# A change to a kernel

A Trainium2 kernel in raw Bass. Each change is traced through the code before it is run; then its result is given, and at the end why.

## The inputs

From the reference program:

~~~python
kernel_name = 'mk_audio_tower_d1_tok_aud1d512_r4_067c72'
~~~

The reference program's inputs, by name, type and shape:

~~~text
x: float32 [32, 40000]
L0_ffn_Wq: float32 [512, 128]
L0_ffn_bq: float32 [512]
L0_ffn_ln_g: float32 [64]
L0_ffn_ln_b: float32 [64]
L0_ffn_keys0: float32 [64, 32]
L0_ffn_keys1: float32 [64, 32]
L0_ffn_expert_down: float32 [4096, 128]
L0_ffn_expert_up: float32 [4096, 128]
~~~

## The kernel

This version passes the check below. Parts that the changes do not touch are left out, as marked.

~~~python
from contextlib import ExitStack
import numpy as np
import concourse.bass as bass
from concourse import mybir
F32 = mybir.dt.float32
BF16 = mybir.dt.bfloat16
I32 = mybir.dt.int32
U32 = mybir.dt.uint32
ALU = mybir.AluOpType
ACT = mybir.ActivationFunctionType
AX = mybir.AxisListType
D = 128
B, LEN = 32, 40000
NF = LEN // D + 1
TAIL = LEN - (NF - 1) * D
PAIRS = B // 2
PT = 2 * NF
NT = 5
START = [0, 128, 256, 384, PT - 128]
NTILES = PAIRS * NT
CH = [(0, 128), (128, 128), (256, NF - 256)]
H, QD, HALF, KEYS, TOP = 8, 64, 32, 64, 16
CAND = [(0, 1, 16, 0), (1, 1, 8, 16), (2, 2, 5, 24), (4, 4, 3, 34), (8, 8, 1, 46)]
NC = 54
NC8 = 38
FOLD = [(slice(34, 38), 0, 12), (slice(38, 42), 0, 8), (slice(42, 46), 0, 4), (slice(50, 54), 0, 4),
        (slice(46, 50), 1, 4), (slice(32, 34), 1, 12)]
NX, NY = 32, 4
NS = 4
NG, NQ = 4, 32
PICKED = -1000.0
SHIFT = 64.0
BASE = 768.0
RSQRT_MAGIC = float(0x5F3759DF)
RING = [0, 1, 0, 1, 2]
F_USES = [
# ... lines 37 to 39 left out
READ = {"VAR": ("stat_full", 1, 1), "ST0": ("stdT_full", 2, 1), "ST1": ("stdT_full", 2, 2)}
# ... lines 41 to 50 left out
def ring_use(k, t):
    return 2 * k + t // 2 if t < NT - 1 else k
def after(eng, sem, value):
    if isinstance(value, int) and value <= 0:
        return
    eng.wait_ge(sem, value)
def exists(k, t, lag):
    return not isinstance(k, int) or 0 <= NT * k + t - lag < NTILES
def build(nc, x, Wq, bq, ln_g, ln_b, keys0, keys1, down, up, ident_d, dct_d, indc_d, sel_d, row8_d, sel3_d, out):
    h2_dram = nc.dram_tensor("h2_scratch", [B * NF, D], F32).ap()
    out_rows = out.rearrange("b f d -> (b f) d")
    ctx = ExitStack()
    with ctx:
        def sb(name, shape, dt=F32):
            return ctx.enter_context(nc.sbuf_tensor(name, shape, dt))
        def pb(name, shape):
            return ctx.enter_context(nc.psum_tensor(name, shape, F32))
        def sem(name):
            return ctx.enter_context(nc.semaphore(name))
        ident = sb("ident", [128, 128])
        dct = sb("dct", [128, D + 1])
# ... lines 72 to 78 left out
        c15 = sb("c15", [128, 80])
        WcT = sb("WcT", [128, 512])
        WK = sb("WK", [128, 1024])
        bKs = sb("bKs", [81, 1024], BF16)
        WB = sb("WB", [128, 16])
# ... lines 84 to 93 left out
        kxh = sb("kxh", [64, 2])
        ky = sb("ky", [64, 2])
        ka = sb("ka", [64, 2])
        KB = sb("KB", [128, 256])
        DT = sb("DT", [128, 128])
        upR = sb("upR", [128, NY, D])
        xin = sb("xin", [128, 2, 3, D])
        xT = sb("xT", [128, PT])
        hcs = sb("hcs", [128, 2, 3, D + 1])
        xns = sb("xns", [128, 2, 3, D + 1])
        xnT = xT
        E = sb("E", [128, 2, 3, NF])
# ... lines 106 to 160 left out
        WD = sb("WD", [128, 3, 3 * NY, NQ])
        ws = sb("ws", [128, NY, NQ])
        GL = sb("GL", [128, NY, NT, NQ])
        G = sb("G", [128, NY, NQ])
# ... lines 165 to 169 left out
        wq_in = spare[:, 0:512].rearrange("p (c d) -> p c d", c=4)
        bqB = spare[:, 512:1024]
        gbq = spare[:, 1024:1536]
        kp = spare[0:64, 1536:2048].rearrange("p (c d) -> p c d", c=4)
# ... lines 174 to 176 left out
        down_in = spare[:, 3584:3712]
# ... lines 178 to 182 left out
        sel3 = spare1[0:9, 2560:2803]
# ... lines 184 to 191 left out
        SC = pb("SC", [128, 1024])
        U = pb("U", [128, 512])
        EB = pb("EB", [128, 512])
        STE = EB[:, 0:256]
        QB = [pb(f"QB{i}", [128, 512]) for i in range(2)]
        FO = QB[1][:, 384:512]
        FB = [pb(f"FB{i}", [128, 512]) for i in range(2)]
        names = """loaded zeroed wqT_full bmean_full wmean_full wcT_full bqc_in_full gbq_full bm_half bqT_full kss_part
            kseed_full knewton kn_full kbT_full dT_full weights_ready x_full xT_copied ss1_full sv1 seed1_full
            newton1 xn_full xnT_copied e_full rden_full h2c_full ss2_full sv2 seed2_full newton2 h2_full
            hid_full hidTn_full sq_full v3_full seed3_full newton3 std_full stdT_full hidT_full
            inner_full gelu_full gl_full hcs_full scores_full sraw_full eb_full
            rn_steps halves_full vs_full cs_full idxf_full ci_full c2_full zexp_full m_full wexp_full zs_full
            rz_full wz_full y_full st_full w1_full rest1_full w2_full rest2_full w3_full his_full lo_full
# ... lines 206 to 212 left out
        f_full = [sem("f0_full"), sem("f1_full")]
        def f_use(name):
            bank = 0 if name in F_USES[0] else 1
            return bank, F_USES[bank].index(name)
        def f_claim(eng, name, j):
            b, i = f_use(name)
            what, per, at = READ[F_USES[b][i - 1]]
            after(eng, s[what], per * (j if i else j - 1) + at)
            return FB[b]
        def f_wait(eng, name, j):
            b, i = f_use(name)
            eng.wait_ge(f_full[b], len(F_USES[b]) * j + i + 1)
            return FB[b]
        def drive(eng, slot, front, late):
            for t in range(-1, NT):
                for p in range(4):
                    front(0, t, p)
                    late(t, p)
            front(1, -1, 2)
            front(1, -1, 3)
            slot(-1, NT - 1, 1)
            slot(-1, NT - 1, 2)
            slot(-1, NT - 1, 3)
            def pair(k, fronts):
                for t in range(NT):
                    for p in range(4):
                        slot(k, t, p)
                        if fronts > 0:
                            front(k + 1, t, p)
                        if fronts > 1 and t == NT - 1 and p >= 2:
                            front(k + 2, -1, p)
            for k in range(PAIRS):
                pair(k, min(2, PAIRS - 1 - k))
            for t in range(NT):
                for p in range(4):
                    slot(PAIRS, t, p)
        block = ctx.enter_context(nc.Block())
        @block.sync
        def _(sp):
            for i in range(3):
                sp.sem_inc(out_stored[i], 16)
            loads = [(ident[:], ident_d), (dct[:], dct_d), (sel3[:], sel3_d),
                     (indc[:], indc_d.rearrange("p (c h) -> p c h", h=24)), (sel[:], sel_d), (row8[:], row8_d),
                     (gcol[0:64, :], ln_g.unsqueeze(1)), (gcol[64:128, :], ln_g.unsqueeze(1)),
                     (wq_in[:], Wq.rearrange("(c p) d -> p c d", p=128)),
                     (bqB[:], bq.unsqueeze(0).to_broadcast([128, 512])),
                     (gB[:], ln_g.unsqueeze(0).to_broadcast([128, QD])),
                     (bB[:], ln_b.unsqueeze(0).to_broadcast([128, QD])),
                     (kin[:, 0, :], keys0), (kin[:, 1, :], keys1), (down_in[:], down[0:128, :])]
            loads += [(upR[32 * g:32 * g + 32, :, :], up[0:128, :].rearrange("(x y) d -> x y d", y=NY))
                      for g in range(NG)]
            for dst, src in loads:
                sp.dma_start(dst, src).then_inc(s["loaded"], 16)
            def load_x(j):
                if isinstance(j, int) and j == 0:
                    sp.wait_ge(s["zeroed"], 1)
                else:
                    sp.wait_ge(f_full[1], len(F_USES[1]) * (j - 1) + 1)
                for b in range(2):
                    clip = x[bass.ds(2 * j + b, 1), :]
                    sp.dma_start(xin[:, b, 0:2, :], clip[:, 0:256 * D].rearrange("o (c p d) -> (o p) c d", c=2, d=D)
                                 ).then_inc(s["x_full"], 16)
                    sp.dma_start(xin[0:NF - 257, b, 2, :],
                                 clip[:, 256 * D:(NF - 1) * D].rearrange("o (p d) -> (o p) d", d=D)
                                 ).then_inc(s["x_full"], 16)
                    sp.dma_start(xin[NF - 257:NF - 256, b, 2, 0:TAIL], clip[:, (NF - 1) * D:LEN]
                                 ).then_inc(s["x_full"], 16)
            def front(j, t, p):
                if (t, p) == (2, 0):
                    if not isinstance(j, int) or j + 1 < PAIRS:
                        load_x(j + 1)
                if (t, p) in ((2, 1), (2, 2)):
                    b = p - 1
                    row = (2 * j + b) * NF
                    sp.wait_ge(s["h2_full"], 2 * j + b + 1)
                    sp.dma_start(h2_dram[bass.ds(row, 256), :].rearrange("(c p) d -> p c d", c=2),
                                 h2n[:, b, 0:2, :]).then_inc(h2_stored[b], 16)
                    sp.dma_start(h2_dram[bass.ds(row + 256, NF - 256), :],
                                 h2n[0:NF - 256, b, 2, :]).then_inc(h2_stored[b], 16)
            def slot(k, t, p):
                if p != 3:
                    return
                if exists(k, t, 5):
                    n = NT * k + t - 5
                    sp.wait_ge(s["fin_full"], n + 1)
                    row = PT * k + (START[t] - PT)
                    lead = 0 if t < NT - 1 else START[3] + 128 - START[4]
                    sp.dma_start(out_rows[bass.ds(row + lead, 128 - lead), :],
                                 ofin[lead:128, RING[t], :]).then_inc(out_stored[RING[t]], 16)
                if exists(k, t, 3):
                    n, tt = NT * k + t - 3, (t - 3) % NT
                    kk = k if t >= 3 else k - 1
                    after(sp, s["fin_full"], n - 1)
                    for b in range(2):
                        sp.wait_ge(h2_stored[b], 32 * kk + 32)
                    sp.dma_start(res[:, RING[tt], :], h2_dram[bass.ds(PT * kk + START[tt], 128), :]
                                 ).then_inc(res_full[RING[tt]], 16)
            load_x(0)
            drive(sp, slot, front, lambda t, p: None)
            for i, uses in enumerate((2 * PAIRS, 2 * PAIRS, PAIRS)):
                sp.wait_ge(out_stored[i], 16 * uses + 16)
        @block.tensor
        def _(pe):
            mm = nc.tensor.matmul
            def setup():
                pe.wait_ge(s["loaded"], 16 * 19)
                for c in range(4):
                    last = nc.tensor.transpose(U[:, 128 * c:128 * c + 128], wq_in[:, c, :], ident[:])
                last.then_inc(s["wqT_full"], 1)
                nc.tensor.transpose(QB[0][:, 0:128], down_in[:], ident[:]).then_inc(s["dT_full"], 1)
                pe.wait_ge(s["bqc_in_full"], 1)
                for c in range(4):
                    last = mm(QB[1][:, c:c + 1], bqB[0:1, 128 * c:128 * c + 128], ident[0:1, 0:1], start=True, stop=True)
                last.then_inc(s["bqT_full"], 1)
                pe.wait_ge(s["kn_full"], 4)
                for i in range(4):
                    last = nc.tensor.transpose(SC[:, 64 * i:64 * i + 64], kp[:, i, :], ident[0:64, 0:64])
                last.then_inc(s["kbT_full"], 1)
                pe.wait_ge(s["weights_ready"], 5)
            def transposes(name, j, src, rows_done):
                b = int(name[-1])
                bank = f_claim(pe, name, j)
                rows_done()
                for c, (st, n) in enumerate(CH):
                    last = nc.tensor.transpose(bank[:, st:st + n], src[0:n, b, c, 0:D], ident[0:n, 0:n])
                last.then_inc(f_full[f_use(name)[0]], 1)
            def front(j, t, p):
                if (t, p) == (-1, 3):
                    for b in range(2):
                        transposes(f"xT{b}", j, xin, lambda: pe.wait_ge(s["x_full"], 96 * j + 96))
                if (t, p) == (-1, 3):
                    for b in range(2):
                        bank = f_claim(pe, f"hc{b}", j)
                        pe.wait_ge(s["xT_copied"], 2 * j + b + 1)
                        for c, (st, n) in enumerate(CH):
# ... lines 348 to 350 left out
                if (t, p) == (0, 3):
                    for b in range(2):
                        transposes(f"xnT{b}", j, xns, lambda: pe.wait_ge(s["xn_full"], 2 * j + b + 1))
                if (t, p) in ((0, 3), (1, 0)):
                    b = t
                    for c, (st, n) in enumerate(CH):
# ... lines 357 to 359 left out
                        mm(bank[0:n, 0:NF], xnT[:, NF * b + st:NF * b + st + n], xnT[:, NF * b:NF * b + NF],
                           start=True, stop=True).then_inc(f_full[f_use(name)[0]], 1)
                if (t, p) == (1, 1):
                    for b in range(2):
# ... lines 364 to 399 left out
            def inner(k):
                pe.wait_ge(s["sraw_full"], NT * k + NT)
                for y in range(NY):
                    at = 160 * y if y < 3 else 512
                    for g in range(NG):
                        w = DT[:, y:128:NY]
                        last = mm(SC[32 * g:32 * g + 32, at:at + 160], w, hidT[:, :, NQ * g:NQ * g + NQ], start=True, stop=True)
                last.then_inc(s["inner_full"], 1)
            def scores(k1, t1):
                pe.wait_ge(s["hidT_full"], k1 + 1)
                pe.wait_ge(s["stdT_full"], 2 * k1 + 2)
                after(pe, s["sraw_full"], NT * k1 + t1)
                after(pe, s["gelu_full"], k1)
                for half in range(2):
                    cols = slice(512 * half, 512 * half + 512)
                    mm(SC[:, cols], hidT[:, t1, :], WK[:, cols], start=True, stop=False)
                    last = mm(SC[:, cols], stdT[:, t1, :], bKs[:, cols], start=False, stop=True)
                last.then_inc(s["scores_full"], 1)
            def rows(src, eye, dst, end):
                for a in range(2):
                    last = mm(dst[:, 128 * a:128 * a + 128], src[:, 16 * a:16 * a + 16, :].rearrange("p c h -> p (c h)"),
                              eye[:], start=(a == 0), stop=False, skip_group_check=True)
                for i, (cells, a, row) in enumerate(FOLD):
                    w = H * (cells.stop - cells.start)
                    last = mm(dst[8 * row:8 * row + w, 128 * a:128 * a + 128],
                              src[:, cells, :].rearrange("p c h -> p (c h)"), eye[:], start=False,
                              stop=(end and i == len(FOLD) - 1), skip_group_check=True)
                return last
            def less(buf, i):
                return mm(U[:, 0:256], minusb[:], wp[:, buf, i, :], start=False, stop=(i == 1), skip_group_check=True)
            def slot(k, t, p):
                n = NT * k + t
                if p == 0 and t == NT - 1 and exists(k, 0, 0):
                    inner(k)
                if p == 1 and exists(k, t, -1):
                    k1, t1 = (k, t + 1) if t < NT - 1 else (k + 1, 0)
                    scores(k1, t1)
                if p == 1 and exists(k, t, 3):
                    pe.wait_ge(s["w1_full"], n - 2)
                    less(RING[(t - 3) % NT], 0).then_inc(s["rest1_full"], 1)
                if p == 2 and exists(k, t, 3):
                    pe.wait_ge(s["w2_full"], n - 2)
                    less(RING[(t - 3) % NT], 1).then_inc(s["rest2_full"], 1)
                if p == 3 and exists(k, t, 5):
                    after(pe, s["wd_full"], 4 * (n - 4) + 2 if exists(k, t, 4) else 4 * NTILES)
                    pe.wait_ge(s["gd_full"], n - 4)
                    pe.wait_ge(res_full[RING[t]], 16 * ring_use(k - 1, t) + 16)
                    for y in range(NY):
                        mm(FO, Gd[:, y, :], upR[:, y, :], start=(y == 0), stop=False)
                    mm(FO, ident[:], res[:, RING[t], :], start=False, stop=True).then_inc(s["fo_full"], 1)
                if exists(k, t, 4):
                    buf = RING[(t - 4) % NT]
                    if p == 0:
                        pe.wait_ge(s["alpha_full"], n - 3)
                        pe.wait_ge(s["bw_full"], n - 3)
                    bank = QB[p % 2]
                    after(pe, s["wd_full"], 4 * (n - 4) + p - 1)
                    bwv = bw[:, buf, :, :].rearrange("p s (a g q) -> p s a g q", a=2, g=NG)
                    for u in range(8):
                        for a in range(2):
                            last = mm(bank[:, 48 * u:48 * u + 48], alpha[:, buf, a, :, 8 * p + u],
                                      bwv[:, :, a, :, 8 * p + u], start=(a == 0), stop=(a == 1))
                    last.then_inc(s["quads_full"], 1)
                if p == 3 and exists(k, t, 2):
                    after(pe, s["lo_full"], n - 2)
                    pe.wait_ge(s["y_full"], n - 1)
                    rows(Ye, identb, STE, True).then_inc(s["eb_full"], 1)
                    after(pe, s["w3_full"], n - 2)
                    rows(Yw, ident, U[:, 0:256], False).then_inc(s["st_full"], 1)
            def late(t, p):
                if (t, p) == (-1, 2):
                    for c in range(4):
                        nc.tensor.transpose(U[:, 128 * c:128 * c + 128], WgT[:, 128 * c:128 * c + 128], ident[:])
                    for c in range(4):
                        last = nc.tensor.transpose(EB[:, 9 * c:9 * c + 9], Bm[:, 128 * c:128 * c + 128], ident[0:9, 0:9])
                    last.then_inc(s["wgn_psum"], 1)
                if (t, p) == (0, 2):
                    pe.wait_ge(s["wgn_full"], 1)
                    for c in range(4):
                        mm(SC[:, 256 * c:256 * c + 256], WgN[:, c, :], KB[:], start=True, stop=True)
                    for c in range(4):
                        last = mm(QB[c // 2][0:9, 256 * (c % 2):256 * (c % 2) + 256], BmT[:, c, :], KB[:],
                                  start=True, stop=True)
                    last.then_inc(s["wk_psum"], 1)
                if (t, p) == (1, 2):
                    pe.wait_ge(s["wk_full"], 1)
                    pe.wait_ge(s["bk_steps"], 8)
                    pe.wait_ge(s["identb_full"], 3)
                    for half in range(2):
                        for i in range(3):
                            last = mm(SC[0:81, 512 * half:512 * half + 512], sel3b[:, i, :],
                                      bk[:, i, 512 * half:512 * half + 512], start=(i == 0), stop=(i == 2))
                    last.then_inc(s["bks_psum"], 1)
                if (t, p) == (4, 3):
                    pe.wait_ge(s["bks_full"], 1)
            setup()
            drive(pe, slot, front, late)
        @block.scalar
        def _(act):
            A = nc.scalar.activation
            def setup():
                act.wait_ge(s["kbT_full"], 1)
                A(KB[:], SC[:, 0:256], ACT.Copy).then_inc(s["weights_ready"], 1)
                act.wait_ge(s["dT_full"], 1)
                A(DT[:], QB[0][:, 0:128], ACT.Copy).then_inc(s["weights_ready"], 1)
                act.wait_ge(s["bqT_full"], 1)
                A(bqc[:], QB[1][:, 0:4], ACT.Copy).then_inc(s["weights_ready"], 1)
                A(identb[:], ident[:], ACT.Copy).then_inc(s["identb_full"], 1)
                A(minusb[:], ident[:], ACT.Copy, scale=-1.0).then_inc(s["identb_full"], 1)
                act.wait_ge(s["weights_ready"], 5)
                act.wait_ge(s["zeroed"], 2)
                A(sel3b[:].rearrange("p j n -> p (j n)"), sel3[:], ACT.Copy).then_inc(s["identb_full"], 1)
            def squares(dst, src, over, b, done):
                for c, (st, n) in enumerate(CH):
                    last = A(over[0:n, b, c, 0:D], src(c, n), ACT.Square, accum_out=dst[0:n, 3 * b + c:3 * b + c + 1])
                last.then_inc(done, 1)
                return last
            def front(j, t, p):
                if (t, p) == (-1, 3):
                    for b in range(2):
                        bank = f_wait(act, f"xT{b}", j)
                        A(xT[:, NF * b:NF * b + NF], bank[:, 0:NF], ACT.Copy).then_inc(s["xT_copied"], 1)
                if (t, p) == (-1, 3):
                    for b in range(2):
                        bank = f_wait(act, f"hc{b}", j)
                        squares(ss[0], lambda c, n: bank[0:n, 129 * c:129 * c + D], xns, b, s["ss1_full"])
# ... lines 526 to 583 left out
            def slot(k, t, p):
# ... lines 585 to 624 left out
                if p == 1 and exists(k, t, -1):
                    buf = RING[(t + 1) % NT]
                    act.wait_ge(s["scores_full"], n + 2)
                    after(act, s["halves_full"], n)
                    A(sraw[:, buf, :], SC[:], ACT.Copy).then_inc(s["sraw_full"], 1)
                if p == 1 and exists(k, t, 3):
                    act.wait_ge(s["rest1_full"], n - 2)
# ... lines 632 to 645 left out
                    blocks = QB[p % 2][:, 0:384].rearrange("p (u s g) -> p s u g", u=8, g=NG)
                    for g in range(NG):
                        r = slice(32 * g, 32 * g + 32)
                        last = A(WD[r, RING[(t - 4) % NT], :, 8 * p:8 * p + 8], blocks[r, :, :, g], ACT.Copy)
                    last.then_inc(s["wd_full"], 1)
            def late(t, p):
                if (t, p) == (0, 0):
                    act.wait_ge(s["wgn_psum"], 1)
                    A(WgN[:].rearrange("p c d -> p (c d)"), U[:], ACT.Copy)
                    A(BmT[:].rearrange("p c h -> p (c h)"), EB[:, 0:36], ACT.Copy).then_inc(s["wgn_full"], 1)
                if (t, p) == (1, 0):
                    act.wait_ge(s["wk_psum"], 1)
                    A(WK[:], SC[:], ACT.Copy).then_inc(s["wk_full"], 1)
                if (t, p) == (2, 0):
                    act.wait_ge(s["bks_psum"], 1)
                    A(bKs[:], SC[0:81, :], ACT.Copy).then_inc(s["bks_full"], 1)
            setup()
            drive(act, slot, front, late)
        @block.gpsimd
        def _(pool):
            tt = nc.gpsimd.tensor_tensor
            def newton(y, xh, a, c, sem_, base, end=None):
                i = 0
                for r in range(3):
                    for o, p0, p1, op in ((a, y, y, ALU.mult), (a, a, xh, ALU.mult), (a, a, c, ALU.add), (end if end is not None and r == 2 else y, y, a, ALU.mult)):
                        if i:
                            pool.wait_ge(sem_, base + i)
                        tt(o, p0, p1, op).then_inc(sem_, 1)
                        i += 1
            def setup():
                nc.gpsimd.memset(xin[:], 0.0)
                nc.gpsimd.memset(ss[0][:], 1.0)
                nc.gpsimd.memset(ss[1][:], 1.0)
                nc.gpsimd.memset(c15[:], 1.5)
                nc.gpsimd.memset(one[:], 1.0)
                nc.gpsimd.memset(kp[:], 0.0).then_inc(s["zeroed"], 1)
                nc.gpsimd.memset(xns[:], 1.0)
                nc.gpsimd.memset(stdin[:], 0.0)
                nc.gpsimd.memset(Gd[:], 0.0)
                nc.gpsimd.memset(cneg64[:], -SHIFT)
                nc.gpsimd.memset(cpick[:], PICKED + 1.0)
                for c in range(NS):
                    nc.gpsimd.memset(cdig[:, c:c + 1], BASE - float(NY * NX // NS * c))
                nc.gpsimd.memset(cquart[:], -0.75).then_inc(s["zeroed"], 1)
                pool.wait_ge(s["zeroed"], 2)
                nc.gpsimd.memset(stdin[:, :, 0, :, 8:9], 1.0)
                pool.wait_ge(s["kseed_full"], 1)
                newton(ky[:], kxh[:], ka[:], c15[0:64, 0:2], s["knewton"], 0)
            def front(j, t, p):
                if (t, p) == (0, 1):
                    pool.wait_ge(s["seed1_full"], j + 1)
                    newton(sy[0][:], sxh[0][:], sa[:, 0:6], c15[:, 0:6], s["newton1"], 12 * j)
                if (t, p) == (2, 0):
                    pool.wait_ge(s["seed2_full"], j + 1)
                    newton(sy[1][:], sxh[1][:], sa[:, 0:6], c15[:, 0:6], s["newton2"], 12 * j)
                if (t, p) == (3, 3):
                    pool.wait_ge(s["seed3_full"], j + 1)
                    newton(y3[:], xh3[:], sa[:], c15[:, 0:40], s["newton3"], 12 * j)
                    pool.wait_ge(s["newton3"], 12 * j + 12)
                    tt(std[:], v3[:], y3[:], ALU.mult).then_inc(s["std_steps"], 1)
                    def parts(i):
                        return stdin[:, :, i, :, 0:H]
                    def thrice(a):
                        return a.rearrange("p (t h) -> p t h", t=NT).unsqueeze(2).to_broadcast([128, NT, 3, H])
                    by_tile = "p (t h) -> p t h"
                    pool.wait_ge(s["std_steps"], 5 * j + 1)
                    tt(parts(0), thrice(std[:]), thrice(one[:]), ALU.mult).then_inc(s["std_steps"], 1)
                    pool.wait_ge(s["std_steps"], 5 * j + 2)
                    tt(sdr[:].rearrange(by_tile, t=NT), std[:].rearrange(by_tile, t=NT), parts(0)[:, :, 0, :],
                       ALU.subtract).then_inc(s["std_steps"], 1)
                    pool.wait_ge(s["std_steps"], 5 * j + 3)
                    tt(parts(1), thrice(sdr[:]), thrice(one[:]), ALU.mult).then_inc(s["std_steps"], 1)
                    pool.wait_ge(s["std_steps"], 5 * j + 4)
                    tt(sdr[:].rearrange(by_tile, t=NT), sdr[:].rearrange(by_tile, t=NT), parts(1)[:, :, 0, :],
                       ALU.subtract).then_inc(s["std_steps"], 1)
                    pool.wait_ge(s["std_steps"], 5 * j + 5)
                    tt(parts(2), thrice(sdr[:]), thrice(one[:]), ALU.mult).then_inc(s["std_full"], 1)
                    def halves(a):
                        return a.rearrange("p (n a) -> p n a", a=2)
                    def both(a):
                        return a.unsqueeze(2).to_broadcast([128, 40, 2])
                    tt(halves(nB[:]), halves(nB[:]), both(std[:]), ALU.mult).then_inc(s["nrm_steps"], 1)
                    tt(halves(nC[:]), both(v3[:]), C2[:].unsqueeze(1).to_broadcast([128, 40, 2]), ALU.mult
                       ).then_inc(s["nrm_steps"], 1)
                    pool.wait_ge(s["nrm_steps"], 4 * j + 2)
                    tt(nw[:], nA[:], nC[:], ALU.add).then_inc(s["nrm_steps"], 1)
                    pool.wait_ge(s["nrm_steps"], 4 * j + 3)
                    tt(n2[:], nw[:], nB[:], ALU.add).then_inc(s["nrm_steps"], 1)
            def cells(dst, v, done):
                halves = v.rearrange("p (h a) r -> p h a r", a=2)
                for i0, ni, nj, off in CAND:
                    by = "p h (j i) -> p h i j" if i0 == 4 else "p h (i j) -> p h i j"
                    o = dst[:, :, off:off + ni * nj].rearrange(by, i=ni)
                    a0 = halves[:, :, 0, i0:i0 + ni].unsqueeze(3).to_broadcast([128, H, ni, nj])
                    a1 = halves[:, :, 1, 0:nj].unsqueeze(2).to_broadcast([128, H, ni, nj])
                    last = tt(o, a0, a1, ALU.add)
                last.then_inc(done, 1)
            def slot(k, t, p):
                n = NT * k + t
                if p == 0 and exists(k, t, 5):
                    pool.wait_ge(s["wd_full"], 4 * (n - 4))
                    wd = WD[:, RING[t], :, :]
                    tt(ws[:], wd[:, 0:NY, :], wd[:, NY:2 * NY, :], ALU.add).then_inc(s["ws_steps"], 1)
                    pool.wait_ge(s["ws_steps"], 2 * (n - 5) + 1)
                    tt(ws[:], ws[:], wd[:, 2 * NY:3 * NY, :], ALU.add).then_inc(s["ws_steps"], 1)
                    pool.wait_ge(s["ws_steps"], 2 * (n - 5) + 2)
                    pool.wait_ge(s["gl_full"], k)
                    tt(G[:], ws[:], GL[:, :, t, :], ALU.mult).then_inc(s["g_full"], 1)
                if p == 0 and exists(k, t, 1):
                    buf = RING[(t - 1) % NT]
                    pool.wait_ge(s["halves_full"], n)
                    kk, t1 = (k, t - 1) if t else (k - 1, NT - 1)
                    pool.wait_ge(s["rn_steps"], 12 * kk + 12)
                    after(pool, s["cs_full"], n - 1)
                    tt(vs[:], vals[:, buf, :, :], rn[:, 16 * t1:16 * t1 + 16].unsqueeze(2).to_broadcast([128, 16, TOP]), ALU.mult
                       ).then_inc(s["vs_full"], 1)
                    pool.wait_ge(s["vs_full"], n)
                    after(pool, s["wexp_full"], n - 2)
                    cells(cs[:, buf, :, :], vs[:], s["cs_full"])
                if p == 0 and t == 0 and exists(k, t, 0):
                    pool.wait_ge(s["seed4_full"], k + 1)
                    newton(y4[:], xh4[:], na[:], c15[:], s["rn_steps"], 12 * k, rn[:])
                if p == 1 and exists(k, t, 1):
                    buf = RING[(t - 1) % NT]
                    if exists(k, t, 3):
                        pool.wait_ge(s["beta_full"], n - 2)
                    pool.wait_ge(s["idxf_full"], n)
                    cells(ci[:, buf, :, :], idxf[:], s["ci_full"])
                if p == 2 and exists(k, t, 2):
                    buf = RING[(t - 2) % NT]
                    pool.wait_ge(s["rz_full"], n - 1)
                    pool.wait_ge(s["wexp_full"], n - 1)
                    tt(wz[:], wexp[:], rz[:].unsqueeze(2).to_broadcast([128, H, NC]), ALU.mult).then_inc(s["wz_full"], 1)
                    pool.wait_ge(s["wz_full"], n - 1)
                    pool.wait_ge(s["m_full"], n - 1)
                    after(pool, s["st_full"], n - 2)
                    for Y, src in ((Yw, wz[:]), (Ye, ci[:, buf, :, :])):
                        last = tt(Y[:].rearrange("p c h -> p h c"), src, m[:], ALU.mult)
                    last.then_inc(s["y_full"], 1)
                if p == 3 and exists(k, t, 3):
                    buf = RING[(t - 3) % NT]
                    pool.wait_ge(s["w3_full"], n - 2)
                    pool.wait_ge(s["beta_full"], n - 2)
                    after(pool, s["quads_full"], 4 * (n - 4))
                    for i in range(3):
                        last = tt(bw[:, buf, NY * i:NY * i + NY, :], beta[:, buf, :, :],
                                  wp[:, buf, i, :].unsqueeze(1).to_broadcast([128, NY, 256]), ALU.mult)
                    last.then_inc(s["bw_full"], 1)
            setup()
            drive(pool, slot, front, lambda t, p: None)
        @block.vector
        def _(dve):
            V = nc.vector
            def seed(x_, xh, y, done):
                V.tensor_scalar(xh, x_, -0.5, None, ALU.mult)
                V.tensor_scalar(y.bitcast(I32), x_.bitcast(I32), -0.5, RSQRT_MAGIC, ALU.mult, ALU.add).then_inc(done, 1)
            def heads(ap, n=QD):
                return ap.rearrange("p (h q) -> p h q", q=n)
            def setup():
                dve.wait_ge(s["loaded"], 16 * 19)
                dve.wait_ge(s["zeroed"], 1)
                V.tensor_tensor(ksq[:], kin[:], kin[:], ALU.mult).then_inc(s["kss_part"], 1)
                dve.wait_ge(s["kss_part"], 1)
                V.tensor_reduce(kss[:], ksq[:], AX.X, ALU.add).then_inc(s["kss_part"], 1)
                dve.wait_ge(s["kss_part"], 2)
                V.tensor_scalar(kss[:], kss[:], 1e-24, None, ALU.max).then_inc(s["kss_part"], 1)
                dve.wait_ge(s["kss_part"], 3)
                seed(kss[:], kxh[:], ky[:], s["kseed_full"])
                V.tensor_reduce(bmean[:], heads(bqB[:]), AX.X, ALU.add).then_inc(s["bmean_full"], 1)
                dve.wait_ge(s["bmean_full"], 1)
                V.tensor_scalar(bmean[:], bmean[:], 1.0 / QD, None, ALU.mult).then_inc(s["bmean_full"], 1)
                dve.wait_ge(s["bmean_full"], 2)
                V.tensor_tensor(heads(bqB[:]), heads(bqB[:]), bmean[:].unsqueeze(2).to_broadcast([128, H, QD]),
                                ALU.subtract).then_inc(s["bqc_in_full"], 1)
                dve.wait_ge(s["bqc_in_full"], 1)
                V.tensor_tensor(heads(gbq[:]), heads(bqB[:]), gB[:].unsqueeze(1).to_broadcast([128, H, QD]),
                                ALU.mult).then_inc(s["gbq_full"], 1)
                V.tensor_tensor(heads(bm1[:]), heads(sel[:]), bB[0:9, :].unsqueeze(1).to_broadcast([9, H, QD]),
                                ALU.mult)
                dve.wait_ge(s["gbq_full"], 1)
                V.tensor_tensor(Bm[:], row8[:], gbq[0:9, :], ALU.mult).then_inc(s["bm_half"], 1)
                dve.wait_ge(s["bm_half"], 1)
                V.tensor_tensor(Bm[:], Bm[:], bm1[:], ALU.add).then_inc(s["weights_ready"], 1)
                dve.wait_ge(s["wqT_full"], 1)
                V.tensor_reduce(wmean[:], heads(U[:]), AX.X, ALU.add).then_inc(s["wmean_full"], 1)
                dve.wait_ge(s["wmean_full"], 1)
                V.tensor_scalar(wmean[:], wmean[:], 1.0 / QD, None, ALU.mult).then_inc(s["wmean_full"], 1)
                dve.wait_ge(s["wmean_full"], 2)
                V.tensor_tensor(heads(WcT[:]), heads(U[:]), wmean[:].unsqueeze(2).to_broadcast([128, H, QD]),
                                ALU.subtract).then_inc(s["wcT_full"], 1)
                dve.wait_ge(s["wcT_full"], 1)
                V.tensor_tensor(heads(WgT[:]), heads(WcT[:]), gB[:].unsqueeze(1).to_broadcast([128, H, QD]),
                                ALU.mult).then_inc(s["weights_ready"], 1)
                dve.wait_ge(s["knewton"], 12)
                for i in range(4):
                    V.tensor_scalar(kp[:, i, 32 * i:32 * i + 32], kin[:, i % 2, :], ky[:, i % 2:i % 2 + 1], None,
                                    ALU.mult).then_inc(s["kn_full"], 1)
            def row_seed(i, j, done):
                dve.wait_ge((s["ss1_full"], s["ss2_full"])[i], 2 * j + 2)
                V.tensor_scalar(sv[i][:], ss[i][:], 1.0 / D, 1e-5, ALU.mult, ALU.add).then_inc((s["sv1"], s["sv2"])[i], 1)
                dve.wait_ge((s["sv1"], s["sv2"])[i], j + 1)
                seed(sv[i][:], sxh[i][:], sy[i][:], done)
            def front(j, t, p):
                if (t, p) == (0, 1):
                    row_seed(0, j, s["seed1_full"])
                if (t, p) == (1, 3):
                    for b in range(2):
                        bank = f_wait(dve, f"O{b}", j)
                        dve.wait_ge(s["hcs_full"], 2 * j + b + 1)
                        V.reciprocal(rden[:, 3 * b:3 * b + 2], bank[:, 128:258:129])
                        n = CH[2][1]
                        V.reciprocal(rden[0:n, 3 * b + 2:3 * b + 3], bank[0:n, 386:387]).then_inc(s["rden_full"], 1)
                        dve.wait_ge(s["rden_full"], 2 * j + b + 1)
                        for c, (st, n) in enumerate(CH):
                            last = V.scalar_tensor_tensor(out=h2c[0:n, b, c, :], in0=bank[0:n, 129 * c:129 * c + D],
                                                          scalar=rden[0:n, 3 * b + c:3 * b + c + 1], in1=hcs[0:n, b, c, 0:D],
                                                          op0=ALU.mult, op1=ALU.add)
                        last.then_inc(s["h2c_full"], 1)
                if (t, p) == (2, 1):
                    row_seed(1, j, s["seed2_full"])
                if (t, p) == (3, 3):
                    bank = f_wait(dve, "VAR", j)
                    stat = bank[:, 0:40 * NT].rearrange("p (t n) -> p t n", t=NT)
                    V.tensor_scalar(v3[:].rearrange("p (t h) -> p t h", t=NT), stat[:, :, 0:H], 1e-5, None, ALU.add
                                    ).then_inc(s["v3_full"], 1)
                    V.tensor_copy(nA[:].rearrange("p (t n) -> p t n", t=NT), stat[:, :, 8:24])
                    V.tensor_tensor(nB[:].rearrange("p (t n) -> p t n", t=NT), stat[:, :, 24:40],
                                    Bc2[:].unsqueeze(1).to_broadcast([128, NT, 16]), ALU.add).then_inc(s["stat_full"], 1)
                    dve.wait_ge(s["v3_full"], j + 1)
                    seed(v3[:], xh3[:], y3[:], s["seed3_full"])
# ... lines 876 to 962 left out
                            V.match_replace(c2[:, h, :], top[:, h, 8:16], crest[:, h, :], PICKED
                                            ).then_inc(chain if h < H - 1 else s["c2_full"], 1)
                    if exists(k, t, 0):
                        dve.wait_ge(s["top_chain"], 79)
                        dve.sem_clear(s["top_chain"])
            def late(t, p):
                if (t, p) == (0, 2):
                    step = s["wb_steps"]
                    V.tensor_tensor(heads(tmpb[:]), heads(WgT[:]), bB[:].unsqueeze(1).to_broadcast([128, H, QD]), ALU.mult
                                    ).then_inc(step, 1)
                    dve.wait_ge(step, 1)
                    V.tensor_reduce(WB[:], heads(tmpb[:], HALF), AX.X, ALU.add).then_inc(step, 1)
                    dve.wait_ge(step, 2)
                    V.tensor_scalar(WB[:], WB[:], 2.0, None, ALU.mult).then_inc(step, 1)
                    V.tensor_tensor(heads(tmpb[:]), heads(gbq[:]), bB[:].unsqueeze(1).to_broadcast([128, H, QD]), ALU.mult
                                    ).then_inc(step, 1)
                    dve.wait_ge(step, 4)
                    V.tensor_reduce(Bc2[:], heads(tmpb[:], HALF), AX.X, ALU.add).then_inc(step, 1)
                    dve.wait_ge(step, 5)
                    V.tensor_scalar(Bc2[:], Bc2[:], 2.0, None, ALU.mult)
                    V.tensor_tensor(bsq[:], bB[:], bB[:], ALU.mult).then_inc(step, 1)
                    dve.wait_ge(step, 6)
                    V.tensor_reduce(C2[:], heads(bsq[:], HALF), AX.X, ALU.add).then_inc(step, 1)
                    V.tensor_tensor(gsq[:], gcol[:], gcol[:], ALU.mult).then_inc(step, 1)
                    dve.wait_ge(step, 8)
                    V.tensor_scalar(indc[:, :, 8:24], indc[:, :, 8:24], gsq[:], None, ALU.mult).then_inc(step, 1)
                if (t, p) == (1, 0):
                    step = s["bk_steps"]
                    dve.wait_ge(s["wk_psum"], 1)
                    for half in range(2):
                        cols = slice(512 * half, 512 * half + 512)
                        src = QB[half][0:9, :]
                        V.tensor_copy(bk[:, 0, cols], src).then_inc(step, 1)
                        dve.wait_ge(step, 4 * half + 1)
                        V.tensor_tensor(bkr[:, cols], src, bk[:, 0, cols], ALU.subtract).then_inc(step, 1)
                        dve.wait_ge(step, 4 * half + 2)
                        V.tensor_copy(bk[:, 1, cols], bkr[:, cols]).then_inc(step, 1)
                        dve.wait_ge(step, 4 * half + 3)
                        V.tensor_tensor(bk[:, 2, cols], bkr[:, cols], bk[:, 1, cols], ALU.subtract).then_inc(step, 1)
            setup()
            drive(dve, slot, front, late)
def constants():
    kk = np.arange(D)[:, None].astype(np.float64)
    tt = np.arange(D)[None, :].astype(np.float64)
    basis = np.cos(np.pi * (2.0 * tt + 1.0) * kk / (2.0 * D))
    scale = np.full((D, 1), np.sqrt(2.0 / D))
    scale[0, 0] = np.sqrt(1.0 / D)
    basis = (scale * basis).astype(np.float32).astype(np.float64)
    mean = basis.mean(axis=0, keepdims=True)
    dct = np.concatenate([(basis - mean).T, mean.T], axis=1).astype(np.float32)
    rows = np.arange(128)
    indc = np.zeros((128, 4, 24), np.float32)
    for c in range(4):
        indc[rows, c, 2 * c + rows // QD] = 1.0 / QD
        indc[rows, c, 8 + 4 * c + rows // HALF] = 1.0
    sel3 = np.zeros((9, 3, 3, 3, 9), np.float32)
    for j in range(3):
        for i in range(3):
            sel3[np.arange(9), j, i, j, np.arange(9)] = 1.0
    sel = np.zeros((9, 512), np.float32)
    for h in range(H):
        sel[h, QD * h:QD * h + QD] = 1.0
    row8 = np.zeros((9, 512), np.float32)
    row8[8] = 1.0
    return {"ident": np.eye(128, dtype=np.float32), "dct": dct, "indc": indc.reshape(128, 96),
            "sel": sel, "row8": row8, "sel3": sel3.reshape(9, 243)}
_INS = ["x", "L0_ffn_Wq", "L0_ffn_bq", "L0_ffn_ln_g", "L0_ffn_ln_b", "L0_ffn_keys0", "L0_ffn_keys1",
        "L0_ffn_expert_down", "L0_ffn_expert_up"]
def kernel(**inputs):
# ... lines 1032 to 1035 left out
    for name, a in [(n, inputs[n]) for n in _INS] + list(constants().items()):
        a = np.ascontiguousarray(a)
        arrays[f"in_{name}"] = a
        args.append(nc.dram_tensor(f"in_{name}", a.shape, mybir.dt.from_np(a.dtype), kind="ExternalInput").ap())
    out = nc.dram_tensor("out_0", (B, NF, D), F32, kind="ExternalOutput").ap()
# ... lines 1041 to 1044 left out
~~~

## The check

Each version is built for the chip and then run in the instruction-level simulator with its race detector on. The run must end, and the outputs must be finite and agree with the reference within bounds. A version can fail by a data race, a semaphore race, a deadlock, NaN or inf, wrong values, a read of memory that it has not written, or a refusal by the build. The simulator fills memory that was never written with NaN and refuses most reads of bytes that still belong to an earlier tile. The race detector takes semaphore waits and drains, with what follows from them, as order. Queue order serves between TensorE's matmuls and transposes, except in the row-tile case below; on another engine it does not order a compute instruction's write after an earlier compute instruction's read, whatever the distance. It also counts as data races, when nothing orders them, two engines on one PSUM bank and 32-partition quadrant, reads included; two matmuls from different row tiles of one tiling mode into one bank and quadrant; and two Pool instructions in which different Q7 cores both read or both write the same 16 partitions, the cores being counted from each operand's start partition. A wait on an engine's compute instruction covers its earlier compute instructions. Most reads of SBUF or PSUM bytes last written under another tensor's name are refused, padding included.

## Change 1, to the kernel above

~~~diff
--- before.py
+++ after.py
@@ -196,7 +196,7 @@
         QB = [pb(f"QB{i}", [128, 512]) for i in range(2)]
         FO = QB[1][:, 384:512]
         FB = [pb(f"FB{i}", [128, 512]) for i in range(2)]
-        names = """loaded zeroed wqT_full bmean_full wmean_full wcT_full bqc_in_full gbq_full bm_half bqT_full kss_part
+        names = """loaded head_loaded xin_zeroed zeroed wqT_full bmean_full wmean_full wcT_full bqc_in_full gbq_full bm_half bqT_full kss_part
             kseed_full knewton kn_full kbT_full dT_full weights_ready x_full xT_copied ss1_full sv1 seed1_full
             newton1 xn_full xnT_copied e_full rden_full h2c_full ss2_full sv2 seed2_full newton2 h2_full
             hid_full hidTn_full sq_full v3_full seed3_full newton3 std_full stdT_full hidT_full
@@ -229,8 +229,8 @@
                     front(0, t, p)
                     late(t, p)
             front(1, -1, 2)
+            slot(-1, NT - 1, 1)
             front(1, -1, 3)
-            slot(-1, NT - 1, 1)
             slot(-1, NT - 1, 2)
             slot(-1, NT - 1, 3)
             def pair(k, fronts):
@@ -251,7 +251,7 @@
         def _(sp):
             for i in range(3):
                 sp.sem_inc(out_stored[i], 16)
-            loads = [(ident[:], ident_d), (dct[:], dct_d), (sel3[:], sel3_d),
+            loads = [(sel3[:], sel3_d),
                      (indc[:], indc_d.rearrange("p (c h) -> p c h", h=24)), (sel[:], sel_d), (row8[:], row8_d),
                      (gcol[0:64, :], ln_g.unsqueeze(1)), (gcol[64:128, :], ln_g.unsqueeze(1)),
                      (wq_in[:], Wq.rearrange("(c p) d -> p c d", p=128)),
@@ -261,11 +261,11 @@
                      (kin[:, 0, :], keys0), (kin[:, 1, :], keys1), (down_in[:], down[0:128, :])]
             loads += [(upR[32 * g:32 * g + 32, :, :], up[0:128, :].rearrange("(x y) d -> x y d", y=NY))
                       for g in range(NG)]
-            for dst, src in loads:
-                sp.dma_start(dst, src).then_inc(s["loaded"], 16)
+            for dst, src in ((ident[:], ident_d), (dct[:], dct_d)):
+                sp.dma_start(dst, src).then_inc(s["head_loaded"], 16)
             def load_x(j):
                 if isinstance(j, int) and j == 0:
-                    sp.wait_ge(s["zeroed"], 1)
+                    sp.wait_ge(s["xin_zeroed"], 1)
                 else:
                     sp.wait_ge(f_full[1], len(F_USES[1]) * (j - 1) + 1)
                 for b in range(2):
@@ -308,27 +308,14 @@
                     sp.dma_start(res[:, RING[tt], :], h2_dram[bass.ds(PT * kk + START[tt], 128), :]
                                  ).then_inc(res_full[RING[tt]], 16)
             load_x(0)
+            for dst, src in loads:
+                sp.dma_start(dst, src).then_inc(s["loaded"], 16)
             drive(sp, slot, front, lambda t, p: None)
             for i, uses in enumerate((2 * PAIRS, 2 * PAIRS, PAIRS)):
                 sp.wait_ge(out_stored[i], 16 * uses + 16)
         @block.tensor
         def _(pe):
             mm = nc.tensor.matmul
-            def setup():
-                pe.wait_ge(s["loaded"], 16 * 19)
-                for c in range(4):
-                    last = nc.tensor.transpose(U[:, 128 * c:128 * c + 128], wq_in[:, c, :], ident[:])
-                last.then_inc(s["wqT_full"], 1)
-                nc.tensor.transpose(QB[0][:, 0:128], down_in[:], ident[:]).then_inc(s["dT_full"], 1)
-                pe.wait_ge(s["bqc_in_full"], 1)
-                for c in range(4):
-                    last = mm(QB[1][:, c:c + 1], bqB[0:1, 128 * c:128 * c + 128], ident[0:1, 0:1], start=True, stop=True)
-                last.then_inc(s["bqT_full"], 1)
-                pe.wait_ge(s["kn_full"], 4)
-                for i in range(4):
-                    last = nc.tensor.transpose(SC[:, 64 * i:64 * i + 64], kp[:, i, :], ident[0:64, 0:64])
-                last.then_inc(s["kbT_full"], 1)
-                pe.wait_ge(s["weights_ready"], 5)
             def transposes(name, j, src, rows_done):
                 b = int(name[-1])
                 bank = f_claim(pe, name, j)
@@ -338,6 +325,8 @@
                 last.then_inc(f_full[f_use(name)[0]], 1)
             def front(j, t, p):
                 if (t, p) == (-1, 3):
+                    if j == 0:
+                        pe.wait_ge(s["head_loaded"], 32)
                     for b in range(2):
                         transposes(f"xT{b}", j, xin, lambda: pe.wait_ge(s["x_full"], 96 * j + 96))
                 if (t, p) == (-1, 3):
@@ -467,13 +456,29 @@
                     after(pe, s["w3_full"], n - 2)
                     rows(Yw, ident, U[:, 0:256], False).then_inc(s["st_full"], 1)
             def late(t, p):
-                if (t, p) == (-1, 2):
+                if (t, p) == (0, 2):
+                    pe.wait_ge(s["loaded"], 16 * 17)
+                    for c in range(4):
+                        last = nc.tensor.transpose(U[:, 128 * c:128 * c + 128], wq_in[:, c, :], ident[:])
+                    last.then_inc(s["wqT_full"], 1)
+                    nc.tensor.transpose(QB[0][:, 0:128], down_in[:], ident[:]).then_inc(s["dT_full"], 1)
+                if (t, p) == (1, 2):
+                    pe.wait_ge(s["bqc_in_full"], 1)
+                    for c in range(4):
+                        last = mm(QB[1][:, c:c + 1], bqB[0:1, 128 * c:128 * c + 128], ident[0:1, 0:1], start=True, stop=True)
+                    last.then_inc(s["bqT_full"], 1)
+                    pe.wait_ge(s["kn_full"], 4)
+                    for i in range(4):
+                        last = nc.tensor.transpose(SC[:, 64 * i:64 * i + 64], kp[:, i, :], ident[0:64, 0:64])
+                    last.then_inc(s["kbT_full"], 1)
+                    pe.wait_ge(s["weights_ready"], 5)
+                if (t, p) == (1, 3):
                     for c in range(4):
                         nc.tensor.transpose(U[:, 128 * c:128 * c + 128], WgT[:, 128 * c:128 * c + 128], ident[:])
                     for c in range(4):
                         last = nc.tensor.transpose(EB[:, 9 * c:9 * c + 9], Bm[:, 128 * c:128 * c + 128], ident[0:9, 0:9])
                     last.then_inc(s["wgn_psum"], 1)
-                if (t, p) == (0, 2):
+                if (t, p) == (2, 0):
                     pe.wait_ge(s["wgn_full"], 1)
                     for c in range(4):
                         mm(SC[:, 256 * c:256 * c + 256], WgN[:, c, :], KB[:], start=True, stop=True)
@@ -481,7 +486,7 @@
                         last = mm(QB[c // 2][0:9, 256 * (c % 2):256 * (c % 2) + 256], BmT[:, c, :], KB[:],
                                   start=True, stop=True)
                     last.then_inc(s["wk_psum"], 1)
-                if (t, p) == (1, 2):
+                if (t, p) == (2, 3):
                     pe.wait_ge(s["wk_full"], 1)
                     pe.wait_ge(s["bk_steps"], 8)
                     pe.wait_ge(s["identb_full"], 3)
@@ -492,7 +497,6 @@
                     last.then_inc(s["bks_psum"], 1)
                 if (t, p) == (4, 3):
                     pe.wait_ge(s["bks_full"], 1)
-            setup()
             drive(pe, slot, front, late)
         @block.scalar
         def _(act):
@@ -516,6 +520,8 @@
                 return last
             def front(j, t, p):
                 if (t, p) == (-1, 3):
+                    if j == 0:
+                        act.wait_ge(s["zeroed"], 2)
                     for b in range(2):
                         bank = f_wait(act, f"xT{b}", j)
                         A(xT[:, NF * b:NF * b + NF], bank[:, 0:NF], ACT.Copy).then_inc(s["xT_copied"], 1)
@@ -649,17 +655,18 @@
                         last = A(WD[r, RING[(t - 4) % NT], :, 8 * p:8 * p + 8], blocks[r, :, :, g], ACT.Copy)
                     last.then_inc(s["wd_full"], 1)
             def late(t, p):
-                if (t, p) == (0, 0):
+                if (t, p) == (1, 3):
+                    setup()
+                if (t, p) == (2, 0):
                     act.wait_ge(s["wgn_psum"], 1)
                     A(WgN[:].rearrange("p c d -> p (c d)"), U[:], ACT.Copy)
                     A(BmT[:].rearrange("p c h -> p (c h)"), EB[:, 0:36], ACT.Copy).then_inc(s["wgn_full"], 1)
-                if (t, p) == (1, 0):
+                if (t, p) == (2, 1):
                     act.wait_ge(s["wk_psum"], 1)
                     A(WK[:], SC[:], ACT.Copy).then_inc(s["wk_full"], 1)
-                if (t, p) == (2, 0):
+                if (t, p) == (3, 1):
                     act.wait_ge(s["bks_psum"], 1)
                     A(bKs[:], SC[0:81, :], ACT.Copy).then_inc(s["bks_full"], 1)
-            setup()
             drive(act, slot, front, late)
         @block.gpsimd
         def _(pool):
@@ -673,7 +680,7 @@
                         tt(o, p0, p1, op).then_inc(sem_, 1)
                         i += 1
             def setup():
-                nc.gpsimd.memset(xin[:], 0.0)
+                nc.gpsimd.memset(xin[:], 0.0).then_inc(s["xin_zeroed"], 1)
                 nc.gpsimd.memset(ss[0][:], 1.0)
                 nc.gpsimd.memset(ss[1][:], 1.0)
                 nc.gpsimd.memset(c15[:], 1.5)
@@ -689,8 +696,10 @@
                 nc.gpsimd.memset(cquart[:], -0.75).then_inc(s["zeroed"], 1)
                 pool.wait_ge(s["zeroed"], 2)
                 nc.gpsimd.memset(stdin[:, :, 0, :, 8:9], 1.0)
-                pool.wait_ge(s["kseed_full"], 1)
-                newton(ky[:], kxh[:], ka[:], c15[0:64, 0:2], s["knewton"], 0)
+            def late(t, p):
+                if (t, p) == (0, 1):
+                    pool.wait_ge(s["kseed_full"], 1)
+                    newton(ky[:], kxh[:], ka[:], c15[0:64, 0:2], s["knewton"], 0)
             def front(j, t, p):
                 if (t, p) == (0, 1):
                     pool.wait_ge(s["seed1_full"], j + 1)
@@ -792,7 +801,7 @@
                                   wp[:, buf, i, :].unsqueeze(1).to_broadcast([128, NY, 256]), ALU.mult)
                     last.then_inc(s["bw_full"], 1)
             setup()
-            drive(pool, slot, front, lambda t, p: None)
+            drive(pool, slot, front, late)
         @block.vector
         def _(dve):
             V = nc.vector
@@ -802,7 +811,7 @@
             def heads(ap, n=QD):
                 return ap.rearrange("p (h q) -> p h q", q=n)
             def setup():
-                dve.wait_ge(s["loaded"], 16 * 19)
+                dve.wait_ge(s["loaded"], 16 * 17)
                 dve.wait_ge(s["zeroed"], 1)
                 V.tensor_tensor(ksq[:], kin[:], kin[:], ALU.mult).then_inc(s["kss_part"], 1)
                 dve.wait_ge(s["kss_part"], 1)
@@ -966,7 +975,9 @@
                         dve.wait_ge(s["top_chain"], 79)
                         dve.sem_clear(s["top_chain"])
             def late(t, p):
-                if (t, p) == (0, 2):
+                if (t, p) == (0, 1):
+                    setup()
+                if (t, p) == (2, 1):
                     step = s["wb_steps"]
                     V.tensor_tensor(heads(tmpb[:]), heads(WgT[:]), bB[:].unsqueeze(1).to_broadcast([128, H, QD]), ALU.mult
                                     ).then_inc(step, 1)
@@ -986,7 +997,7 @@
                     V.tensor_tensor(gsq[:], gcol[:], gcol[:], ALU.mult).then_inc(step, 1)
                     dve.wait_ge(step, 8)
                     V.tensor_scalar(indc[:, :, 8:24], indc[:, :, 8:24], gsq[:], None, ALU.mult).then_inc(step, 1)
-                if (t, p) == (1, 0):
+                if (t, p) == (2, 2):
                     step = s["bk_steps"]
                     dve.wait_ge(s["wk_psum"], 1)
                     for half in range(2):
@@ -999,7 +1010,6 @@
                         V.tensor_copy(bk[:, 1, cols], bkr[:, cols]).then_inc(step, 1)
                         dve.wait_ge(step, 4 * half + 3)
                         V.tensor_tensor(bk[:, 2, cols], bkr[:, cols], bk[:, 1, cols], ALU.subtract).then_inc(step, 1)
-            setup()
             drive(dve, slot, front, late)
 def constants():
     kk = np.arange(D)[:, None].astype(np.float64)
~~~

### Trace

1. The diff in order.
 - Names: `head_loaded` and `xin_zeroed` are added.
 - `drive`: `slot(-1, NT - 1, 1)` moves ahead of `front(1, -1, 3)` for every engine.
 - SP: `ident` and `dct` signal `head_loaded`. `load_x(0)` waits `xin_zeroed`. The other loads follow it on `loaded`.
 - PE: `setup` disappears. Its parts go to late (0,2) (U, QB0) and (1,2) (QB1, SC). The wgn part moves to (1,3) (U, EB), wk to (2,0) (SC, QB), bks to (2,3) (SC). Front (0,-1,3) waits `head_loaded` 32.
 - ACT: `setup` moves to late (1,3), the wgn copies to (2,0), WK to (2,1), bKs to (3,1). Front (0,-1,3) waits `zeroed` 2.
 - Pool: `xin` memset increments `xin_zeroed`. The key newton moves to late (0,1).
 - DVE: `setup` moves to late (0,1) with `loaded` 16*17. The WB steps move to (2,1), the bk steps to (2,2).

2. Do the load counts match? The remaining list is sel3, indc, sel, row8 (4), two gcol (6), wq_in (7), bqB (8), gB, bB (10), two kin (12), down_in (13), four upR (17). 17 × 16 = 272 is the full total, and `head_loaded` reaches exactly 32. Both waits ask for the complete count, which is what the Trainium skill's DMA page requires before data may be taken as landed.

3. Is `xin` ordered? Pool: `memset(xin[:], 0.0).then_inc(s["xin_zeroed"], 1)`. SP waits on it, then issues six DMAs of 16, so `x_full` reaches 96. PE waits `96 * j + 96` at j=0, so memset, then DMA, then transpose is a chain. Rows and columns outside the DMA, such as the 64 columns after TAIL, come from the memset under the same tensor name. Closed.

4. The early fronts lost the setup waits. What do they read? PE at (-1,3) needs `ident` and `dct`: `head_loaded` 32. ACT writes `xns` and `ss[0]`, which Pool memsets; `act.wait_ge(s["zeroed"], 2)` sits before the first Square, and the second increment is on `cquart`, after both memsets. DVE's `row_seed(0)` now runs before DVE's own `zeroed` wait, but it waits `ss1_full` 2, raised by ACT after `zeroed` 2, so the memset bytes of `ss[0]` are ordered through ACT. Pool's newton1 reads `c15` after `pool.wait_ge(s["zeroed"], 2)`, which is still in setup.

5. Is there a cycle around DVE's late (0,1)? DVE needs `wqT_full` from PE late (0,2). Printed PE work before that is only at (-1,3), needing SP loads and ACT's `xT_copied`. DVE then needs `knewton` 12. Pool reaches late (0,1) after newton1, whose `seed1_full` DVE raised in front (0,1), before setup. Pool waits `kseed_full`, raised in DVE setup ahead of DVE's `wqT_full` and `knewton` waits. No cycle.

6. Is there a cycle at PE late (1,2)? PE waits `bqc_in_full` (DVE setup), then `kn_full` 4 (end of DVE setup), raises `kbT_full`, and then waits `weights_ready` 5. The five are DVE's Bm and WgT and ACT's KB, DT, bqc. ACT's setup is at late (1,3), one step later than the PE wait. Would ACT be held at front (1,3) by PE work of (1,3)? ACT's fronts up to there are partly left out. The printed DVE front (1,3) consumes `O{b}`, and PE's last printed front start before this is (1,1); later PE conditions are left out. ACT could get through on PE work already issued. ACT setup's waits are `kbT_full`, `dT_full`, `bqT_full`, all raised before PE blocks. No cycle is visible.

7. The rest of the late chain. PE (1,3) raises `wgn_psum`; ACT (2,0) raises `wgn_full`; PE (2,0) raises `wk_psum`; ACT (2,1) raises `wk_full` and DVE (2,2) `bk_steps` 8; PE (2,3) takes both and raises `bks_psum`; ACT (3,1) raises `bks_full`; PE waits for it at (4,3). Each consumer stands at the same or a later position than its producer. DVE (2,1) comes after `row_seed(1)`, waiting on `ss2_full` from ACT; where ACT raises it is left out.

8. PSUM reuse.
 - U: transposes at (0,2), DVE reads for wmean and WcT, rewrite at (1,3). PE's `weights_ready` 5 includes WgT, issued after those reads, and a wait covers earlier instructions.
 - QB0: ACT's DT read precedes `weights_ready` 5 and hence wk at (2,0).
 - QB1: the bqc read, likewise.
 - SC: the KB read is in `weights_ready`; the WK read ends with `wk_full` before bks; the bKs read ends with `bks_full` before `scores(0)`.
 - EB: BmT is read before `wgn_full`. DVE's QB reads end with `bk_steps` 8, taken by PE at (2,3), long before quads.
 - The K=1, K=9 and K=64 operands differ in row extent from the K=128 ones. In QB1 and SC a reader's semaphore separates the two kinds; in EB the K=9 transposes are followed only by slot work after `wgn_full`. No row-tile overlap.

9. Does DVE's late (2,1) reading `WgT` have order after its write in setup? DVE never waits `weights_ready`. The Trainium skill says the DRAIN does not make same-engine read-after-write safe. Between them DVE front (1,3) has `dve.wait_ge(s["rden_full"], 2 * j + b + 1)`, a wait on a DVE instruction later than the WgT write, which covers it. `gbq` was already waited by `gbq_full`.

10. Consumers of results that now come later. `indc`'s scaling and `WB` finish at DVE (2,1); the PE lines that use them are left out. PE late (2,3) waits `bk_steps` 8, on DVE instructions after those, so any PE use from t=3 is ordered; DVE reads VAR only at (3,3). Pool's read of `C2` at (3,3) follows `seed3_full`, and DVE reads its own `Bc2` after later self-waits. ACT's `bqc` is followed by ACT's own `weights_ready` 5. `sel3` read by ACT follows `weights_ready` 5, raised by a DVE that waited `loaded`.

11. Do the long-lived `spare` views (`wq_in`, `kp`, `down_in`, `gbq`) collide with fronts? The definition of `spare` is left out. The passing code already read `gbq` during fronts at late (0,2), so part of it had to outlive early fronts; the others now live to (1,2) and `gbq` to (2,1). No printed front writes `spare`. This stays a residual risk.

12. The moved slot: `slot(-1,4,1)` gives n = -1 and `exists(-1,4,-1)` is 0 >= 0, so `scores(0,0)` runs. It needs `hidT_full` 1 and `stdT_full` 2, which belong to pair 0, not to front(1,-1,3). ACT then waits `scores_full` 1. In `pair`, slot(k,4,1) also precedes front(k+2,-1,3). SP returns for p=1; Pool's lag-1 test is negative. No cycle among printed lines.

13. Weighing. No fault is established. The riskiest new access is PE's rewrite of U at (1,3), closed by `weights_ready` 5; after it comes the early write of `ss`/`xns`, closed by ACT's `zeroed` 2. The doubt left is in unprinted fronts and the aliasing of `spare`, where a race or a deadlock could hide. The forecast is a pass.

Verdict before the run: it passes the check (chance of passing: 80 in 100).

### Result

The version passed the check. It also gave the right result on a Trainium2 chip.

## Why change 1 passed

A near version failed with a data race:

~~~text
RaceCondition: Single-core race (core 0)
WRITE(xns) without proper synchronization with prior op WRITE(xns) which is Pool instruction #11, but this WRITE is only synchronized with Pool instructions through #5.
Prior Instruction I-18054 :  PL Memset out=[dt.float32@xns_set:[[774, 128], [1, 774]]] mode=Const constant=1065353216 
Current Instruction I-12053 : ACT Activation wait:S[f0_full]>=2 out=[dt.float32@xns_set:[[774, 128], [1, 128]], dt.float32@ss1_set:[[6, 128], [1, 1]]] in=[dt.float32@FB0_set:[[512, 128], [1, 128]], 0, 1, 0] func=ActivationFunctionType.Square 
~~~

From that version to this one:

~~~diff
--- before.py
+++ after.py
@@ -521,4 +521,6 @@
             def front(j, t, p):
                 if (t, p) == (-1, 3):
+                    if j == 0:
+                        act.wait_ge(s["zeroed"], 2)
                     for b in range(2):
                         bank = f_wait(act, f"xT{b}", j)
~~~

The most exposed place is pair 0's early front. ACT's `setup()`, which held `act.wait_ge(s["zeroed"], 2)`, moved to late (1,3), and PE no longer waits for all loads first. The front at (-1,3) then runs `squares(ss[0], ..., xns, ...)`, writing `xns` and `ss[0]`, both memset by Pool.

The only other printed chain reaching ACT is `xin_zeroed`, SP's load, `x_full`, PE's transposes and `f_full`. Its Pool end is the `xin` memset. The `xns` memset stands six Pool memsets later, so that chain does not cover it.

The near version lacked only `act.wait_ge(s["zeroed"], 2)` under `if j == 0:`. Its message names exactly this pair: Pool's memset of `xns`, #11, against ACT's Square, synchronised only through #5. The gap of six matches the code, so #5 is likely the `xin` memset. The Square's wait on `f0_full` orders it after PE, not after Pool's later work.

The restored wait needs the second `zeroed` increment, on `cquart`, issued after both memsets; by the checker's rule a wait on an engine's compute instruction covers its earlier compute instructions. In the kernel before the change, ACT's `setup()` ran that wait before `drive`. This version also gave the right result on the chip; the near version there is not run.

The trace in hindsight. Step 4 decided it: it named the `xns` and `ss[0]` memsets and closed them with ACT's `zeroed` 2, the line the near version lacked. Step 13 put the U rewrite first and this access second.

Step 11 has a false part: "the others now live to (1,2)". `wq_in` and `down_in` are last read by PE at late (0,2); of those listed, only `kp` is read at (1,2). Step 6's list of the waits in ACT's `setup()` is short: it leaves out `weights_ready` 5, filled by ACT's own three Copies and DVE's two, and `zeroed` 2, so its finding of no cycle stands.

Steps 6, 8, 10 and 11 rest partly on left-out fronts or the unprinted definition of `spare`. The pass settles those doubts for the checker: no deadlock or race arose there. The chip's right result supports this run only.

To carry over. When an engine's setup moves behind its first loop work, list the waits that go with it and check that each buffer the early work overwrites is still ordered after its memset; a chain that starts at an earlier memset on that queue does not cover a later one.
